# A change to a kernel

A Trainium2 kernel in Tile for eight cores. Each change is traced through the code before it is run; then its result is given, and at the end why.

## The inputs

From the reference program:

~~~python
kernel_name = 'mk_sandwich_d1_jaxref_r4_60825c'
~~~

The reference program's inputs, by name, type and shape, before any split over the cores:

~~~text
L0_attn_hidden_states: bfloat16 [4, 1024, 512]
L0_attn_Wq: bfloat16 [2048, 512]
L0_attn_bq: bfloat16 [2048]
L0_attn_Wk: bfloat16 [512, 512]
L0_attn_bk: bfloat16 [512]
L0_attn_Wv: bfloat16 [512, 512]
L0_attn_bv: bfloat16 [512]
L0_attn_Wo: bfloat16 [512, 2048]
L0_ffn_gate_w: bfloat16 [32, 512]
L0_ffn_bias_corr: bfloat16 [32]
L0_ffn_up_w: bfloat16 [32, 256, 512]
L0_ffn_down_w: bfloat16 [32, 512, 256]
L0_ffn_shared_up_w: bfloat16 [1024, 512]
L0_ffn_shared_down_w: bfloat16 [512, 1024]
~~~

## The kernel

This version passes the check below.

~~~python
import contextlib
import numpy as np
import concourse.bass as bass
import concourse.tile as tile
from concourse import mybir
from concourse.libnrt import PhysicalAddress, get_dma_mask_from_physical, logical_to_physical_core_id
F = mybir.dt.float32
B = mybir.dt.bfloat16
U32 = mybir.dt.uint32
A = mybir.AluOpType
AF = mybir.ActivationFunctionType
X = mybir.AxisListType.X
PSUM = bass.MemoryType.PSUM
POOL = mybir.EngineType.Pool
GROUPS = [list(range(8))]
PAD = -(2.0 ** 99)
HIT = -(2.0 ** 100)
def input_shard_spec():
    c8 = ("core_a", "core_b", "hbm")
    return {
        "L0_attn_hidden_states": (("core_a", "core_b"), "hbm", None),
        "L0_attn_Wq": (c8, None),
        "L0_attn_Wk": (c8, None),
        "L0_attn_Wv": (c8, None),
        "L0_attn_Wo": (None, c8),
        "L0_ffn_up_w": (c8, None, None),
        "L0_ffn_down_w": (c8, None, None),
        "L0_ffn_shared_up_w": (c8, None),
        "L0_ffn_shared_down_w": (None, c8),
    }
def _phys(arm, rank):
    return logical_to_physical_core_id(arm.logical - arm.logical % 8 + rank)
def _mask(arm, src, dst):
    return get_dma_mask_from_physical(_phys(arm, src), _phys(arm, dst))
def _send(cc, arm, dst_rank, out_ap, in_ap, sem):
    pa = PhysicalAddress.from_phys(_phys(arm, dst_rank))
    cc.remote_dma(out_ap, in_ap, remote_sem=sem, pid=pa.pnc, routing_id=pa.rid,
                  dma_engine_mask=_mask(arm, arm.logical % 8, dst_rank))
def _constants():
    p = np.arange(128)
    e, rt = p // 32, p % 32
    c = {}
    c["ident"] = np.eye(128)
    c["tri"] = (p[:, None] <= p[None, :])
    same = e[:, None] == e[None, :]
    c["pre"] = same & (rt[:, None] < rt[None, :])
    c["inc"] = same & (rt[:, None] <= rt[None, :])
    c["iota"] = np.tile(np.arange(256)[None, :], (128, 1))
    c["row"] = 128 * rt[:, None]
    cb = np.concatenate([np.asarray(v, np.float32) for v in c.values()], 1)
    cols, off = {}, 0
    for k, v in c.items():
        cols[k] = (off, v.shape[1])
        off += v.shape[1]
    f = {}
    f["slot"] = p[:, None] + 128 * np.arange(2)[None, :]
    f["trash"] = 3968.0 + p[:, None] + 128 * (np.arange(8)[None, :] % 2)
    cf = np.concatenate([np.asarray(v, np.float32) for v in f.values()], 1)
    off = 0
    for k, v in f.items():
        cols[k] = (off, v.shape[1])
        off += v.shape[1]
    return cb, cf, cols
def kernel(tc, ins, outs):
    import ml_dtypes
    nc = tc.nc
    V = nc.vector
    i = {k[3:]: v[tuple(slice(None) for _ in v.shape)] for k, v in ins.items()}
    out = outs[0][:, :, :]
    xin = i["attn_hidden_states"]
    cb_, cf_, ccol = _constants()
    ctb = nc.inline_tensor(cb_.astype(ml_dtypes.bfloat16), name="ctb")
    ctf = nc.inline_tensor(cf_, name="ctf")
    xg = nc.dram_tensor("xg", [4096, 512], B)
    dense = nc.dram_tensor("dense", [4096 + 256, 512], B)
    with contextlib.ExitStack() as st:
        sb = st.enter_context(tc.tile_pool(name="sb", bufs=1))
        wk = st.enter_context(tc.tile_pool(name="wk", bufs=2))
        ps = st.enter_context(tc.tile_pool(name="ps", bufs=1, space=PSUM))
        def trp():
            return ps.tile([128, 8, 128], B, name="tr", tag="mm", bufs=4)
        def mmp(shape):
            return ps.tile(shape, F, name="mm", tag="mm", bufs=4)
        def pair(which):
            return ps.tile([128, 2, 512], F, name="pr" + which, tag="pr" + which)
        def after(dma, ins):
            tc.add_manual_dep(dma.ins, ins.ins.name,
                              mybir.DependencyInfo(mybir.DependencyClass.Sync, mybir.DependencyReason.DATA),
                              reason="the send takes the DMA engines first")
        def transpose8(blocks, dst, eng):
            tp = trp()
            for n, b_ in enumerate(blocks):
                nc.tensor.transpose(tp[:, n, :], b_, ident)
            n = len(blocks)
            if eng == "a":
                nc.scalar.copy(dst, tp[:, 0:n, :])
            else:
                V.tensor_copy(dst, tp[:, 0:n, :])
        nc.scalar.preload_act_table_set("natural_log_exp_and_others")
        x = sb.tile([128, 4, 512], B, name="x")
        cst = sb.tile([128, cb_.shape[1]], B, name="cst")
        csf = sb.tile([128, cf_.shape[1]], F, name="csf")
        early = sb.tile([128, 16384], B, name="early", tag="FIN")
        def part_of(o, cnt, pat=None, **kw):
            ap = early[:, o:o + cnt]
            return ap.rearrange(pat, **kw) if pat else ap
        xnT = part_of(0, 2048, "p (a f) -> p a f", a=4)
        wkvn = part_of(2048, 1024, "p (n f) -> p n f", n=2)
        wkvs = part_of(3072, 512)
        wkv = part_of(6144, 4096, "p (r f) -> p r f", r=8)
        wqs = part_of(10240, 1024)
        won = part_of(11264, 1024, "p (a f) -> p a f", a=4)
        sun = part_of(12288, 512)
        sdn = part_of(12800, 512, "p (a f) -> p a f", a=4)
        wqn = part_of(13312, 1024, "p (a f) -> p a f", a=2)
        xT = part_of(14336, 2048, "p (t a f) -> p t a f", t=4, a=4)
        eun = sb.tile([128, 4, 2, 512], B, name="eun", tag="HS")
        edn = sb.tile([128, 4, 4, 256], B, name="edn", tag="YE")
        ld = nc.sync.dma_start
        la = nc.scalar.dma_start
        ld(out=cst[:, 0:128], in_=ctb[:, 0:128])
        for n, name in enumerate(("attn_Wk", "attn_Wv")):
            la(out=wkvn[0:64, n, :], in_=i[name])
        for t in range(4):
            ld(out=x[:, t, :], in_=xin[0, t * 128:(t + 1) * 128, :])
        ld(out=wqn, in_=i["attn_Wq"].rearrange("(h p) c -> p h c", p=128))
        gwn = sb.tile([32, 512], B, name="gwn")
        la(out=gwn[:], in_=i["ffn_gate_w"])
        brow = sb.tile([2, 1024], B, name="brow")
        V.memset(brow[:, 0:512], 1.0)
        bqn = sb.tile([16, 128], B, name="bqn")
        gbr = sb.tile([1, 32], B, name="gbr")
        nc.gpsimd.dma_start(out=brow[0:1, 0:512], in_=i["attn_bk"].unsqueeze(0))
        nc.gpsimd.dma_start(out=brow[0:1, 512:1024], in_=i["attn_bv"].unsqueeze(0))
        ld(out=won, in_=i["attn_Wo"].rearrange("(o p) e -> p o e", p=128))
        ld(out=sun, in_=i["ffn_shared_up_w"])
        ld(out=sdn, in_=i["ffn_shared_down_w"].rearrange("(o p) e -> p o e", p=128))
        nc.gpsimd.dma_start(out=bqn[:], in_=i["attn_bq"].rearrange("(h d) -> h d", d=128))
        nc.gpsimd.dma_start(out=gbr[:], in_=i["ffn_bias_corr"].unsqueeze(0))
        ld(out=cst[:, 128:], in_=ctb[:, 128:])
        ld(out=csf[:], in_=ctf[:])
        zero = sb.tile([128, 544], B, name="zero")
        nc.gpsimd.memset(zero[:], 0.0)
        def C(name):
            o, n = ccol[name]
            return (csf if name in ("slot", "trash") else cst)[:, o:o + n]
        ident = C("ident")
        iota = C("iota")
        ones = sb.tile([128, 128], B, name="ones")
        V.memset(ones[:], 1.0)
        def const(v, name):
            t_ = sb.tile([128, 1], F, name=name)
            V.memset(t_[:], v)
            return t_
        eps5, eps6, neg1, one = const(1e-5, "eps5"), const(1e-6, "eps6"), const(-1.0, "neg1"), const(1.0, "one")
        def ln_stats(src, name, mv=None):
            s6 = wk.tile([128, 6], F, name=name + "6", tag="s6")
            V.bn_stats(s6[:], src)
            if mv is None:
                mv = wk.tile([128, 2], F, name=name + "mv", tag="mv")[:]
            V.bn_aggr(mv, s6[:])
            rs = wk.tile([128, 1], F, name=name + "rs", tag="rs", bufs=4)
            nc.scalar.activation(rs[:], mv[:, 1:2], AF.Ln, bias=eps5[:])
            nc.scalar.activation(rs[:], rs[:], AF.Exp, scale=-0.5)
            return mv, rs
        st.enter_context(tc.manual_schedule(engines={mybir.EngineType.PE, mybir.EngineType.Activation, mybir.EngineType.DVE, POOL}))
        xn = sb.tile([128, 4, 512], B, name="xn", tag="N")
        mvx = sb.tile([128, 4, 2], F, name="mvx")
        big = sb.tile([128, 16384], B, name="big", tag="BIG")
        sqT = big[:, 0:8192].rearrange("p (h f) -> p h f", h=16)
        wqT = big[:, 8192:16384].rearrange("p (h c f) -> p h c f", h=16, c=4)
        wqd = big[:, 8192:16384].rearrange("p (r f) -> p r f", r=8)
        def xn_turn(t, eng):
            transpose8([xn[:, t, cc * 128:cc * 128 + 128] for cc in range(4)], xnT[:, :, t * 128:t * 128 + 128], eng)
        tp = trp()
        for n in range(2):
            for cc in range(4):
                nc.tensor.transpose(tp[:, n * 4 + cc, 0:64], wkvn[0:64, n, cc * 128:cc * 128 + 128], ident[0:64, 0:64])
        nc.scalar.copy(wkvs.rearrange("p (a f) -> p a f", a=8), tp[:, :, 0:64])
        with tc.collective(replica_groups=GROUPS, shared_outs=[wkv], sems=1, stream="wkv") as cc_:
            (s0,) = cc_.sems
            inc = cc_.remote_dma_broadcast_einops(wkv, wkvs, remote_sem=s0, repeat="R p f -> S p R f")
            cc_.wait_inc(s0, inc, acquire=[wkv])
        def ln1(t):
            _, rs = ln_stats(x[:, t, :], f"l1{t}", mvx[:, t, :])
            return lambda: V.tensor_scalar(xn[:, t, :], x[:, t, :], mvx[:, t, 0:1], rs[:], A.subtract, A.mult)
        turn = [ln1(0), ln1(1)]
        turn[0]()
        turn[1]()
        transpose8([wqn[:, h, cc * 128:cc * 128 + 128] for h in range(2) for cc in range(4)],
                   wqs.rearrange("p (h f) -> p h f", f=128), "a")
        with tc.collective(replica_groups=GROUPS, shared_outs=[wqd], sems=1, stream="wq") as cc_:
            (s0,) = cc_.sems
            inc = cc_.remote_dma_broadcast_einops(wqd, wqs, remote_sem=s0, repeat="R p f -> S p R f")
            wq_sent = cc_.last_trigger
            cc_.wait_inc(s0, inc, acquire=[wqd])
        after(ld(out=eun[:], in_=i["ffn_up_w"].rearrange("e (h p) d -> p e h d", p=128)), wq_sent)
        after(ld(out=edn[:], in_=i["ffn_down_w"].rearrange("e (o p) h -> p e o h", p=128)), wq_sent)
        turn = [ln1(2), ln1(3)]
        turn[0]()
        turn[1]()
        xn_turn(0, "a")
        xn_turn(1, "a")
        gwp = trp()
        for cc in range(4):
            nc.tensor.transpose(gwp[:, cc, 0:32], gwn[:, cc * 128:cc * 128 + 128], ident[0:32, 0:32])
        gwT = sb.tile([128, 4, 32], B, name="gwT")
        V.tensor_copy(gwT[:], gwp[:, 0:4, 0:32])
        bvp = mmp([128, 512])
        nc.tensor.matmul(bvp[:], lhsT=ones[0:1, :], rhs=brow[0:1, 512:1024], start=True, stop=True)
        bvb = sb.tile([128, 4, 128], F, name="bvb")
        nc.scalar.copy(bvb[:].rearrange("p g e -> p (g e)"), bvp[:])
        bqp = trp()
        nc.tensor.transpose(bqp[:, 0, 0:16], bqn[:], ident[0:16, 0:16])
        bq = sb.tile([128, 16], F, name="bq")
        bq1 = sb.tile([128, 16], F, name="bq1")
        V.tensor_copy(bq[:], bqp[:, 0, 0:16])
        V.tensor_scalar(bq1[:], bq[:], 1.0, None, A.add)
        xn_turn(2, "a")
        xn_turn(3, "v")
        wonp = sb.tile([128, 2, 4, 128], B, name="wonp")
        for a in range(2):
            for hh in range(2):
                for c in range(2):
                    nc.gpsimd.tensor_copy(wonp[:, a, :, 64 * c + 32 * hh:64 * c + 32 * hh + 32],
                                          won[:, :, 128 * hh + 64 * a + 32 * c:128 * hh + 64 * a + 32 * c + 32])
        def wkvT(n, cc):
            return wkv[:, :, n * 256 + cc * 64:n * 256 + cc * 64 + 64]
        sk = sb.tile([128, 4, 512], B, name="sk", tag="S")
        vx = sb.tile([128, 4, 4, 129], B, name="vx", tag="T")
        nc.gpsimd.memset(vx[:, :, :, 128:129], 1.0)
        for t in range(4):
            kp = mmp([128, 512])
            for cc in range(4):
                nc.tensor.matmul(kp[:], lhsT=xnT[:, cc, t * 128:t * 128 + 128], rhs=wkvT(0, cc), start=cc == 0, stop=False)
            nc.tensor.matmul(kp[:], lhsT=ones[0:2, :], rhs=brow[:, 0:512], start=False, stop=True)
            ek = wk.tile([128, 512], B, name="ek", tag="em")
            nc.scalar.activation(ek[:], kp[:], AF.Exp, bias=neg1[:])
            V.scalar_tensor_tensor(out=sk[:, t, :], in0=ek[:], scalar=1.0, in1=kp[:], op0=A.min, op1=A.max)
            vp = mmp([128, 512])
            for cc in range(4):
                nc.tensor.matmul(vp[:], lhsT=xnT[:, cc, t * 128:t * 128 + 128], rhs=wkvT(1, cc), start=cc == 0, stop=cc == 3)
            V.tensor_tensor(vx[:, t, :, 0:128], vp[:].rearrange("p (g e) -> p g e", g=4), bvb[:], A.add)
        def woT(h):
            return wst[:, h // 2, (h % 2) * 512:(h % 2) * 512 + 512]
        def wg(h):
            return wst[:, h // 2, 1024 + (h % 2) * 64:1024 + (h % 2) * 64 + 64]
        def suT(hb, cc):
            return sst[:, hb, cc * 128:cc * 128 + 128]
        def sdT(hb):
            return sst[:, hb, 512:1024]
        kv = sb.tile([128, 4, 129], B, name="kv")
        ksb = sb.tile([128, 4, 32], B, name="ksb")
        def qhead(h):
            qp = mmp([128, 512])
            for cc in range(4):
                nc.tensor.matmul(qp[:], lhsT=wqT[:, h, cc, :], rhs=xnT[:, cc, :], start=cc == 0, stop=cc == 3)
            eq = wk.tile([128, 512], B, name="eq", tag="eq", bufs=3)
            nc.scalar.activation(eq[:], qp[:], AF.Exp, bias=bq[:, h:h + 1])
            em = wk.tile([128, 512], B, name="em", tag="em")
            V.tensor_scalar(em[:], eq[:], 1.0, None, A.min)
            V.scalar_tensor_tensor(out=sqT[:, h, :], in0=qp[:], scalar=bq1[:, h:h + 1], in1=em[:], op0=A.add, op1=A.max)
        rr = {}
        def norm(j):
            np_ = pair("n")[:, 0, :]
            for q4 in range(4):
                nc.tensor.matmul(np_[32 * q4:32 * q4 + 32, :], lhsT=ksb[:, j // 2, :], rhs=sqT[:, 2 * j + q4 % 2, :],
                                 start=True, stop=True, tile_position=(0, 32 * q4))
            r = rr[j] = wk.tile([128, 512], F, name="r", tag="r")
            nc.scalar.activation(r[:], np_, AF.Ln, bias=eps6[:])
            nc.scalar.activation(r[:], r[:], AF.Exp, scale=-1.0)
        def attend(j):
            ap_ = pair("a")
            for a in range(2):
                for q4 in range(4):
                    c0 = 64 * a + 32 * (q4 // 2)
                    nc.tensor.matmul(ap_[32 * q4:32 * q4 + 32, a, :], lhsT=kv[:, j // 2, c0:c0 + 32], rhs=sqT[:, 2 * j + q4 % 2, :],
                                     start=True, stop=True, tile_position=(0, 32 * q4))
            V.tensor_tensor(sqT[:, 2 * j:2 * j + 2, :], ap_[:], rr[j][:].unsqueeze(1).broadcast_to([128, 2, 512]), A.mult)
        zps = {}
        def proj(t, heads=range(16)):
            if t not in zps:
                zps[t] = (mmp([128, 512])[:], mmp([128, 64])[:]) if t == 0 else (lambda q: (q[:, 0, :], q[:, 1, 0:64]))(pair("na"[t % 2]))
            z, lz = zps[t]
            for h in heads:
                at = sqT[:, h, t * 128:t * 128 + 128]
                nc.tensor.matmul(z, lhsT=at, rhs=woT(h), start=h == 0, stop=h == 15)
                nc.tensor.matmul(lz, lhsT=at, rhs=wg(h), start=h == 0, stop=h == 15)
        gbg = sb.tile([128, 2, 32], F, name="gbg")
        gb, ngs = gbg[:, 0, :], gbg[:, 1, :]
        lx = sb.tile([128, 4, 32], F, name="lx")
        def gate_terms():
            gbp = mmp([128, 2, 32])
            nc.tensor.matmul(gbp[:, 0, :], lhsT=ones[0:1, :], rhs=gbr[:], start=True, stop=True)
            for cc in range(4):
                nc.tensor.matmul(gbp[:, 1, :], lhsT=ones[:], rhs=gwT[:, cc, :], start=cc == 0, stop=cc == 3)
            V.tensor_copy(gb, gbp[:, 0, :])
            V.tensor_scalar(ngs, gbp[:, 1, :], -1.0, None, A.mult)
            lxp = mmp([128, 4, 32])
            for t in range(4):
                for cc in range(4):
                    nc.tensor.matmul(lxp[:, t, :], lhsT=xT[:, t, cc, :], rhs=gwT[:, cc, :], start=cc == 0, stop=cc == 3)
            V.tensor_copy(lx[:], lxp[:])
        qhead(0)
        qhead(1)
        kvs = sb.tile([128, 516], B, name="kvs")
        for g2 in range(2):
            kvp = mmp([128, 2, 129])
            for gg in range(2):
                g = g2 * 2 + gg
                for t in range(4):
                    nc.tensor.matmul(kvp[:, gg, :], lhsT=sk[:, t, g * 128:g * 128 + 128], rhs=vx[:, t, g, :], start=t == 0, stop=t == 3)
            if g2:
                V.tensor_copy(kvs[:, g2 * 258:g2 * 258 + 258], kvp[:].rearrange("p g e -> p (g e)"))
            else:
                nc.scalar.copy(kvs[:, g2 * 258:g2 * 258 + 258], kvp[:].rearrange("p g e -> p (g e)"))
        kvr = sb.tile([128, 516], B, name="kvr")
        with tc.collective(replica_groups=GROUPS, shared_outs=[kvr[:]], sems=1, stream="kv") as cc_:
            (s0,) = cc_.sems
            for arm in tc.SwitchCoreId([POOL], n=128):
                r_ = arm.logical % 8
                _send(cc_, arm, r_ ^ 1, kvr[:], kvs[:], s0)
                cc_.wait_inc(s0, _mask(arm, r_ ^ 1, r_).bit_count(), acquire=[kvr[:]])
        wst = sb.tile([128, 8, 1152], B, name="wst", tag="WO")
        sst = sb.tile([128, 8, 1024], B, name="sst")
        wos = sb.tile([128, 1152], B, name="wos")
        sos = sb.tile([128, 1024], B, name="sos")
        transpose8([wonp[:, h, ob, :] for h in range(2) for ob in range(4)],
                   wos[:, 0:1024].rearrange("p (h f) -> p h f", f=128), "v")
        transpose8([sun[:, cc * 128:cc * 128 + 128] for cc in range(4)] + [sdn[:, ob, :] for ob in range(4)],
                   sos[:].rearrange("p (h f) -> p h f", f=128), "a")
        wgp = mmp([128, 2, 32])
        for h in range(2):
            for ob in range(4):
                nc.tensor.matmul(wgp[:, h, :], lhsT=wonp[:, h, ob, :], rhs=gwT[:, ob, :], start=ob == 0, stop=ob == 3)
        wgo = wos[:, 1024:1152].rearrange("p (h a f) -> p h a f", h=2, a=2)
        V.tensor_copy(wgo[:, :, 0, :], wgp[:])
        V.tensor_tensor(wgo[:, :, 1, :], wgp[:], wgo[:, :, 0, :], A.subtract)
        with tc.collective(replica_groups=GROUPS, shared_outs=[wst[:]], sems=1, stream="wo") as cc_:
            (s0,) = cc_.sems
            inc = cc_.remote_dma_broadcast_einops(wst[:], wos[:], remote_sem=s0, repeat="R p f -> S p R f")
            cc_.wait_inc(s0, inc, acquire=[wst[:]])
        with tc.collective(replica_groups=GROUPS, shared_outs=[sst[:]], sems=1, stream="sh") as cc_:
            (s0,) = cc_.sems
            inc = cc_.remote_dma_broadcast_einops(sst[:], sos[:], remote_sem=s0, repeat="R p f -> S p R f")
            wo_sent = cc_.last_trigger
            cc_.wait_inc(s0, inc, acquire=[sst[:]])
        dflat = dense[:, :].rearrange("(a b) c -> a (b c)", b=34).rearrange("a (n f) -> a n f", n=32)
        for n in range(4):
            after(ld(out=dflat[:, 8 * n:8 * n + 8, :], in_=zero[:].unsqueeze(1).broadcast_to([128, 8, 544])), wo_sent)
        for j in range(8):
            if j == 1:
                V.tensor_tensor(kv[:].rearrange("p g e -> p (g e)"), kvs[:], kvr[:], A.add)
                V.tensor_copy(ksb[:], kv[:, :, 128:129].broadcast_to([128, 4, 32]))
            if j > 0:
                qhead(2 * j)
                qhead(2 * j + 1)
            if j > 1:
                attend(j - 2)
            if j > 0:
                norm(j - 1)
        for t in (0, 2):
            transpose8([x[:, t + k, cc * 128:cc * 128 + 128] for k in range(2) for cc in range(4)],
                       xT[:, t:t + 2].rearrange("p t a f -> p (t a) f"), "a")
        proj(0, range(0, 4))
        attend(6)
        norm(7)
        gate_terms()
        proj(0, range(4, 10))
        attend(7)
        proj(0, range(10, 14))
        x1 = sb.tile([128, 4, 512], F, name="x1")
        x1n = sb.tile([128, 4, 512], B, name="x1n", tag="S")
        x1T = sb.tile([128, 4, 512], B, name="x1T", tag="T")
        mall = sb.tile([128, 32, 4], B, name="mall")
        wall = sb.tile([128, 32, 4], B, name="wall")
        gsp = sb.tile([128, 4, 12], F, name="gsp")
        mkp = sb.tile([128, 4, 36], F, name="mkp")
        m8 = sb.tile([128, 2, 4, 8], F, name="m8")
        nc.gpsimd.memset(gsp[:], PAD)
        nc.gpsimd.memset(mkp[:], PAD)
        nc.gpsimd.memset(mkp[:, :, 32:33], HIT)
        scp = sb.tile([128, 4, 33], F, name="scp")
        nc.gpsimd.memset(scp[:, :, 32:33], 1e-20)
        cs = sb.tile([128, 4], F, name="cs")
        xgp = xg[:, :].rearrange("(r t p) c -> t r p c", r=8, t=4)
        def norms(t):
            zp, lz = zps[t]
            u = x1[:, t, :]
            s6 = wk.tile([128, 6], F, name=f"s6{t}", tag="s6")
            V.bn_stats(s6[:], zp)
            yield
            mv = wk.tile([128, 2], F, name=f"mv{t}", tag="mva")
            V.bn_aggr(mv[:], s6[:])
            rs = wk.tile([128, 1], F, name=f"rsa{t}", tag="rsa")
            nc.scalar.activation(rs[:], mv[:, 1:2], AF.Ln, bias=eps5[:])
            nc.scalar.activation(rs[:], rs[:], AF.Exp, scale=-0.5)
            yield
            V.scalar_tensor_tensor(out=u, in0=zp, scalar=rs[:], in1=x[:, t, :], op0=A.mult, op1=A.add)
            V.tensor_tensor(cs[:, t:t + 1], mv[:, 0:1], rs[:], A.mult)
            yield
            nmu = wk.tile([128, 1], F, name="nmu", tag="nmu")
            V.scalar_tensor_tensor(out=nmu[:], in0=cs[:, t:t + 1], scalar=-1.0, in1=mvx[:, t, 0:1], op0=A.mult, op1=A.subtract)
            sq = wk.tile([128, 512], B, name="sq", tag="eq", bufs=3)
            rs2 = wk.tile([128, 1], F, name=f"rsb{t}", tag="rsb")
            nc.scalar.activation(sq[:], u, AF.Square, bias=nmu[:], accum_out=rs2[:])
            nc.scalar.activation(rs2[:], rs2[:], AF.Ln, scale=1.0 / 512, bias=eps5[:])
            nc.scalar.activation(rs2[:], rs2[:], AF.Exp, scale=-0.5)
            lg = wk.tile([128, 32], F, name="lg", tag="lg")
            V.scalar_tensor_tensor(out=lg[:], in0=lz[:, 0:32], scalar=rs[:], in1=lx[:, t, :], op0=A.mult, op1=A.add)
            yield
            V.scalar_tensor_tensor(out=lg[:], in0=lz[:, 32:64], scalar=rs[:], in1=lg[:], op0=A.mult, op1=A.add)
            yield
            V.scalar_tensor_tensor(out=lg[:], in0=ngs, scalar=nmu[:], in1=lg[:], op0=A.mult, op1=A.subtract)
            sc = scp[:, t, 0:32]
            nc.scalar.activation(sc, lg[:], AF.Exp, scale=rs2[:])
            nc.scalar.activation(sc, sc, AF.Ln, bias=one[:])
            nc.scalar.activation(sc, sc, AF.Exp, scale=-1.0)
            yield
            nr = wk.tile([128, 1], F, name="nr", tag="nr")
            V.tensor_tensor(nr[:], nmu[:], rs2[:], A.mult)
            nc.scalar.activation(x1n[:, t, :], u, AF.Identity, scale=rs2[:], bias=nr[:])
            yield
        def route(t0):
            tt = slice(t0, t0 + 2)
            sc = scp[:, tt, 0:32]
            scc = wk.tile([128, 2, 32], F, name="scc", tag="scc")
            V.tensor_tensor(scc[:], sc, gb.unsqueeze(1).broadcast_to([128, 2, 32]), A.add)
            yield
            v4 = scc[:].rearrange("p t (g k) -> p (t g) k", k=4)
            mx = wk.tile([128, 16, 2], F, name="mx", tag="mx")
            sm = wk.tile([128, 16, 2], F, name="sm", tag="sm")
            V.tensor_tensor(mx[:], v4[:, :, 0:2], v4[:, :, 2:4], A.max)
            V.tensor_tensor(sm[:], v4[:, :, 0:2], v4[:, :, 2:4], A.add)
            yield
            ga = wk.tile([128, 16], F, name="ga", tag="ga")
            gm = wk.tile([128, 16], F, name="gm", tag="gm")
            V.tensor_tensor(ga[:], mx[:, :, 0], mx[:, :, 1], A.add)
            V.tensor_tensor(gm[:], sm[:, :, 0], sm[:, :, 1], A.max)
            yield
            V.tensor_tensor(gsp[:, tt, 0:8], ga[:].rearrange("p (t g) -> p t g", g=8), gm[:].rearrange("p (t g) -> p t g", g=8), A.max)
            yield
            for t in (t0, t0 + 1):
                V.max(m8[:, 0, t, :], gsp[:, t, :])
            yield
            V.memset(m8[:, 0, tt, 4:8], PAD)
            yield
            gr = wk.tile([128, 2, 12], F, name="gr", tag="gr")
            for t in (t0, t0 + 1):
                V.match_replace(gr[:, t - t0, :], m8[:, 0, t, :], gsp[:, t, :], HIT)
            yield
            for t in (t0, t0 + 1):
                V.scalar_tensor_tensor(out=mkp[:, t, 0:32].rearrange("p (g k) -> p g k", k=4),
                                       in0=gr[:, t - t0, 0:8].unsqueeze(2).broadcast_to([128, 8, 4]), scalar=HIT,
                                       in1=v4[:, 8 * (t - t0):8 * (t - t0) + 8], op0=A.is_equal, op1=A.mult)
            yield
            for t in (t0, t0 + 1):
                V.max(m8[:, 1, t, :], mkp[:, t, :])
            yield
            V.memset(m8[:, 1, tt, 4:8], PAD)
            yield
            mr = wk.tile([128, 2, 36], F, name="mr", tag="mr")
            for t in (t0, t0 + 1):
                V.match_replace(mr[:, t - t0, :], m8[:, 1, t, :], mkp[:, t, :], HIT)
            yield
            w = wk.tile([128, 2, 33], F, name="w", tag="w")
            ss = wk.tile([128, 2, 2], F, name="ss", tag="ss")
            for t in (t0, t0 + 1):
                V.scalar_tensor_tensor(out=w[:, t - t0, :], in0=mr[:, t - t0, 0:33], scalar=HIT, in1=scp[:, t, :],
                                       op0=A.is_equal, op1=A.mult, accum_out=ss[:, t - t0, 0:1])
            V.tensor_scalar(mall[:, :, tt], mr[:, :, 0:32].rearrange("p t e -> p e t"), HIT, None, A.is_equal)
            yield
            V.reciprocal(ss[:, :, 1], ss[:, :, 0])
            yield
            V.scalar_tensor_tensor(out=wall[:, :, tt].rearrange("p e t -> p t e"), in0=w[:, :, 0:32], scalar=2.5,
                                   in1=ss[:, :, 1:2].broadcast_to([128, 2, 32]), op0=A.mult, op1=A.mult)
            yield
        def together(*gens):
            gens = list(gens)
            while gens:
                for g in list(gens):
                    if next(g, gens) is gens:
                        gens.remove(g)
        def zipped(first, second):
            for _ in first:
                next(second, None)
        def spread(cc_, a):
            inc = cc_.remote_dma_broadcast_einops(xgp[a], x1n[:, a, :], remote_sem=cc_.sems[a], repeat="R p f -> S R p f", exact_deps=True)
            cc_.wait_inc(cc_.sems[a], inc, acquire=[xgp[a]])
        euT = sb.tile([128, 4, 2, 4, 128], B, name="euT")
        edT = sb.tile([128, 4, 2, 512], B, name="edT")
        xx = sb.tile([128, 8192], B, name="xx", tag="WO")
        xe = xx[:, 0:4096].rearrange("p (s f) -> p s f", s=8)
        xeT = xx[:, 4096:8192].rearrange("p (e c f) -> p e c f", e=4, c=4)
        hs = sb.tile([128, 8, 512], B, name="hs", tag="HS")
        def blocks(n):
            e = n // 2
            tp = trp()
            if n % 2 == 0:
                src = [eun[:, e, hb, cc * 128:cc * 128 + 128] for hb in range(2) for cc in range(4)]
                dst = euT[:, e, :, :, :].rearrange("p h c f -> p (h c) f")
            else:
                src = [edn[:, e, ob, hb * 128:hb * 128 + 128] for hb in range(2) for ob in range(4)]
                dst = edT[:, e, :, :].rearrange("p h (o f) -> p (h o) f", f=128)
            for k, b_ in enumerate(src):
                nc.tensor.transpose(tp[:, k, :], b_, ident)
            return lambda: nc.scalar.copy(dst, tp[:])
        def share_up(hb):
            up = mmp([128, 512])
            for cc in range(4):
                nc.tensor.matmul(up[:], lhsT=suT(hb, cc), rhs=x1T[:, cc, :], start=cc == 0, stop=cc == 3)
            def done():
                rl = wk.tile([128, 512], B, name="rl2", tag="em")
                nc.scalar.activation(rl[:], up[:], AF.Relu)
                V.scalar_tensor_tensor(out=hs[:, hb, :], in0=up[:], scalar=0.0, in1=rl[:], op0=A.max, op1=A.mult)
            return done
        with tc.collective(replica_groups=GROUPS, shared_outs=[xg[:, :]], sems=4, stream="xg") as cc_:
            proj(0, range(14, 16))
            proj(1)
            together(norms(0))
            spread(cc_, 0)
            proj(2)
            together(norms(1))
            spread(cc_, 1)
            r01 = route(0)
            proj(3)
            zipped(norms(2), r01)
            spread(cc_, 2)
            cp_ = [blocks(n) for n in range(4)]
            zipped(norms(3), r01)
            spread(cc_, 3)
        r23 = route(2)
        for n in range(4):
            cp_[n]()
            if n < 2:
                cp_.append(blocks(4 + n))
        together(r01, r23)
        cwp = mmp([128, 2, 128])
        nc.tensor.matmul(cwp[:, 0, :], lhsT=mall[:].rearrange("p e t -> p (e t)"), rhs=C("tri"), start=True, stop=True)
        nc.tensor.matmul(cwp[:, 1, :], lhsT=wall[:].rearrange("p e t -> p (e t)"), rhs=ident, start=True, stop=True)
        cw = sb.tile([128, 2, 128], B, name="cw")
        V.tensor_copy(cw[:], cwp[:])
        win = sb.tile([128, 2, 128], B, name="win")
        with tc.collective(replica_groups=GROUPS, shared_outs=[win[:]], sems=1, stream="wt") as cc_:
            (s0,) = cc_.sems
            inc = cc_.remote_dma_broadcast_einops(win[:].rearrange("p a f -> p (a f)"), cw[:].rearrange("p a f -> p (a f)"), remote_sem=s0,
                                                  rearrange="R (S e t) f -> S (e R t) f", sizes=dict(e=4, t=4))
            cc_.wait_inc(s0, inc, acquire=[win[:]])
        cin, wsl = win[:, 0, :], win[:, 1, :]
        cpp = mmp([128, 2])
        nc.tensor.matmul(cpp[:, 0:1], lhsT=C("pre"), rhs=cin[:, 127:128], start=True, stop=True)
        nc.tensor.matmul(cpp[:, 1:2], lhsT=C("inc"), rhs=cin[:, 127:128], start=True, stop=True)
        cpi = sb.tile([128, 2], F, name="cpi")
        V.tensor_copy(cpi[:], cpp[:])
        oa = sb.tile([128, 256], B, name="oa")
        oh = sb.tile([128, 256], B, name="oh")
        cpb = sb.tile([128, 128], B, name="cpb")
        nc.scalar.activation(cpb[:], ones[:], AF.Copy, scale=cpi[:, 0:1])
        V.tensor_scalar(oa[:], iota, cpi[:, 1:2], None, A.is_ge)
        V.scalar_tensor_tensor(out=oh[:], in0=iota, scalar=cpi[:, 0:1], in1=oa[:], op0=A.is_ge, op1=A.subtract)
        for n in range(4, 6):
            cp_[n]()
        il = sb.tile([128, 8], F, name="il")
        gidx = sb.tile([128, 8], U32, name="gidx")
        def ohs(s):
            e, hf = s // 2, s % 2
            return oh[32 * e:32 * e + 32, hf * 128:hf * 128 + 128], slice(32 * e, 32 * e + 32)
        part = sb.tile([128, 4, 8, 512], B, name="part", tag="BIG")
        dv = dense[0:4096, :].rearrange("(s t p) c -> t s p c", s=8, t=4)
        fin = early[:].rearrange("p (r f) -> p r f", r=8)
        rs_block = contextlib.ExitStack()
        rs = rs_block.enter_context(tc.collective(replica_groups=GROUPS, shared_outs=[part[:], fin[:, 1:8, :]], sems=8, stream="rs"))
        for e in range(4):
            gp = mmp([128, 2, 129])
            for hf in range(2):
                l_, pr = ohs(2 * e + hf)
                tp_ = (pr.start, 0)
                nc.tensor.matmul(gp[:, hf, 0:128], lhsT=l_, rhs=cin[pr, :], start=True, stop=False, tile_position=tp_)
                nc.tensor.matmul(gp[:, hf, 0:128], lhsT=l_, rhs=cpb[pr, :], start=False, stop=True, tile_position=tp_)
                nc.tensor.matmul(gp[:, hf, 128:129], lhsT=l_, rhs=C("row")[pr, :], start=True, stop=True, tile_position=tp_)
            for hf in range(2):
                s = 2 * e + hf
                j1 = wk.tile([128, 128], B, name="j1", tag="j1")
                V.tensor_scalar(j1[:], gp[:, hf, 0:128], C("slot")[:, hf:hf + 1], 0.0, A.is_le, A.add, accum_out=il[:, s:s + 1])
            s2 = slice(2 * e, 2 * e + 2)
            V.tensor_tensor(gidx[:, s2], il[:, s2], gp[:, :, 128], A.add)
            for s in (2 * e, 2 * e + 1):
                nc.gpsimd.indirect_dma_start(out=xe[:, s, :], out_offset=None, in_=xg[:, :],
                                             in_offset=bass.IndirectOffsetOnAxis(ap=gidx[:, s:s + 1], axis=0))
        gqs = [pair("n"), pair("a")]
        def gq(s):
            return gqs[s // 4][:, s // 2 % 2, s % 2 * 128:s % 2 * 128 + 128]
        for s in range(8):
            l_, pr = ohs(s)
            nc.tensor.matmul(gq(s), lhsT=l_, rhs=wsl[pr, :], start=True, stop=True, tile_position=(pr.start, 0))
        for n in range(6, 8):
            blocks(n)()
        def x1_turn(t):
            transpose8([x1n[:, t, cc * 128:cc * 128 + 128] for cc in range(4)], x1T[:, :, t * 128:t * 128 + 128], "a")
        ws = sb.tile([128, 8], F, name="ws")
        inv = sb.tile([128, 8], F, name="inv")
        sidx = sb.tile([128, 8], U32, name="sidx")
        def weights(e):
            for s in (2 * e, 2 * e + 1):
                j2 = wk.tile([128, 128], F, name="j2", tag="j2")
                V.scalar_tensor_tensor(out=j2[:], in0=iota[:, 0:128], scalar=il[:, s:s + 1], in1=gq(s), op0=A.is_equal, op1=A.mult, accum_out=ws[:, s:s + 1])
        ht = sb.tile([128, 4, 2, 256], B, name="ht", tag="N")
        ye = sb.tile([128, 8, 512], B, name="ye", tag="YE")
        def fetch(e):
            for hf in range(2):
                transpose8([xe[:, e * 2 + hf, cc * 128:cc * 128 + 128] for cc in range(4)],
                           xeT[:, e, :, hf * 128:hf * 128 + 128], "va"[hf])
        def up_e(e):
            hp = mmp([128, 2, 256])
            for hb in range(2):
                for cc in range(4):
                    nc.tensor.matmul(hp[:, hb, :], lhsT=euT[:, e, hb, cc, :], rhs=xeT[:, e, cc, :], start=cc == 0, stop=cc == 3)
            rl = wk.tile([128, 2, 256], B, name="rl", tag="em")
            nc.scalar.activation(rl[:], hp[:], AF.Relu)
            V.scalar_tensor_tensor(out=ht[:, e, :, :], in0=hp[:], scalar=0.0, in1=rl[:], op0=A.max, op1=A.mult)
        def down_e(e):
            yp = pair("na"[e % 2])
            first = None
            for hf in range(2):
                s = e * 2 + hf
                for hb in range(2):
                    nc.tensor.matmul(yp[:, hf, :], lhsT=ht[:, e, hb, hf * 128:hf * 128 + 128], rhs=edT[:, e, hb, :], start=hb == 0, stop=hb == 1)
            for hf in range(2):
                s = e * 2 + hf
                if hf:
                    V.tensor_scalar(ye[:, s, :], yp[:, hf, :], ws[:, s:s + 1], None, A.mult)
                else:
                    nc.scalar.activation(ye[:, s, :], yp[:, hf, :], AF.Copy, scale=ws[:, s:s + 1])
                sc_ = nc.gpsimd.indirect_dma_start(out=dense[:, :], out_offset=bass.IndirectOffsetOnAxis(ap=sidx[:, s:s + 1], axis=0),
                                                   in_=ye[:, s, :], in_offset=None, compute_op=A.add)
                if hf:
                    tc.declare_no_dep(sc_.ins, first.ins, reason="the two halves of an expert hold different tokens")
                first = sc_
        for e in range(4):
            weights(e)
        V.tensor_scalar(inv[:], il[:], 128.0, None, A.is_ge)
        V.tensor_tensor(inv[:], inv[:], C("trash"), A.mult)
        V.tensor_tensor(sidx[:], inv[:], gidx[:], A.add)
        fetch(0)
        x1_turn(0)
        x1_turn(1)
        up_e(0)
        x1_turn(2)
        x1_turn(3)
        fetch(1)
        down_e(0)
        sup = share_up(0)
        up_e(1)
        sup()
        fetch(2)
        down_e(1)
        sup = share_up(1)
        up_e(2)
        sup()
        sup = share_up(2)
        fetch(3)
        down_e(2)
        sup()
        sup = share_up(3)
        up_e(3)
        sup()
        sup = share_up(4)
        down_e(3)
        sup()
        for hb in range(5, 8):
            share_up(hb)()
        sps = []
        def share_down(t):
            sps.append(mmp([128, 512])[:])
            for hb in range(8):
                nc.tensor.matmul(sps[t], lhsT=hs[:, hb, t * 128:t * 128 + 128], rhs=sdT(hb), start=hb == 0, stop=False)
        for t in range(3):
            share_down(t)
        for a in range(4):
            inc = rs.remote_dma_broadcast_einops(part[:, a], dv[a], remote_sem=rs.sems[a], rearrange="R S p f -> S p R f")
            rs.wait_inc(rs.sems[a], inc, acquire=[part[:, a]])
        ov = out.rearrange("b s c -> (b s) c").rearrange("(r t p) c -> t p r c", t=4, p=128)
        for t in range(4):
            if t == 1:
                share_down(3)
            sp = sps[t]
            for r_ in range(8):
                nc.tensor.matmul(sp, lhsT=ident, rhs=part[:, t, r_, :], start=False, stop=r_ == 7)
            mv, rsf = ln_stats(sp, f"l4{t}")
            nm = wk.tile([128, 1], F, name="nm", tag="nm")
            V.tensor_tensor(nm[:], mv[:, 0:1], rsf[:], A.mult)
            zz = wk.tile([128, 512], F, name="zz", tag="r")
            V.scalar_tensor_tensor(out=zz[:], in0=sp, scalar=rsf[:], in1=x1[:, t, :], op0=A.mult, op1=A.add)
            V.scalar_tensor_tensor(out=nm[:], in0=nm[:], scalar=-1.0, in1=cs[:, t:t + 1], op0=A.mult, op1=A.subtract)
            cols = slice(t * 512, t * 512 + 512)
            nc.scalar.activation(fin[:, 0, cols], zz[:], AF.Identity, bias=nm[:])
            for arm in tc.SwitchCoreId([POOL], n=128):
                r_ = arm.logical % 8
                if r_:
                    _send(rs, arm, 0, fin[:, r_, cols], fin[:, 0, cols], rs.sems[4 + t])
                else:
                    if t == 0:
                        rs.wait_entry_barrier(synchronizes=[fin[:, 1:8, :]])
                    rs.wait_inc(rs.sems[4 + t], sum(_mask(arm, k, 0).bit_count() for k in range(1, 8)), acquire=[fin[:, 1:8, cols]])
            for arm in tc.SwitchCoreId([mybir.EngineType.SP], n=128):
                if arm.logical % 8 == 0:
                    nc.sync.dma_start(out=ov[t], in_=fin[:, :, cols])
        rs_block.close()
~~~

## The check

Each version is built for the chip and then run in the instruction-level simulator with its race detector on. The run must end, and the outputs must be finite and agree with the reference within bounds. A version can fail by a data race, a semaphore race, a deadlock, NaN or inf, wrong values, a read of memory that it has not written, or a refusal by the build. The simulator fills memory that was never written with NaN and refuses most reads of bytes that still belong to an earlier tile. Tile gives a tile its slot at its first write; tiles of one tag take their slots in the order in which the code first writes them, while other ready work may be reordered; a deadlock over slots is found when the kernel is built. The race detector takes semaphore waits and drains, with what follows from them, as order. Queue order serves between TensorE's matmuls and transposes, except in the row-tile case below; on another engine it does not order a compute instruction's write after an earlier compute instruction's read, whatever the distance. It also counts as data races, when nothing orders them, two engines on one PSUM bank and 32-partition quadrant, reads included; two matmuls from different row tiles of one tiling mode into one bank and quadrant; and two Pool instructions in which different Q7 cores both read or both write the same 16 partitions, the cores being counted from each operand's start partition. A wait on an engine's compute instruction covers its earlier compute instructions. Most reads of SBUF or PSUM bytes last written under another tensor's name are refused, padding included.

## Change 1, to the kernel above

~~~diff
--- before.py
+++ after.py
@@ -148,6 +148,8 @@
         iota = C("iota")
         ones = sb.tile([128, 128], B, name="ones")
         V.memset(ones[:], 1.0)
+        wu = sb.tile([128, 512], B, name="wu")
+        V.memset(wu[:], 0.0)
         def const(v, name):
             t_ = sb.tile([128, 1], F, name=name)
             V.memset(t_[:], v)
@@ -177,6 +179,11 @@
             for cc in range(4):
                 nc.tensor.transpose(tp[:, n * 4 + cc, 0:64], wkvn[0:64, n, cc * 128:cc * 128 + 128], ident[0:64, 0:64])
         nc.scalar.copy(wkvs.rearrange("p (a f) -> p a f", a=8), tp[:, :, 0:64])
+        def warm(n):
+            wp = pair("n")
+            for _ in range(n):
+                nc.tensor.matmul(wp[:, 0, :], lhsT=ones[:], rhs=wu[:], start=True, stop=True)
+        warm(4)
         with tc.collective(replica_groups=GROUPS, shared_outs=[wkv], sems=1, stream="wkv") as cc_:
             (s0,) = cc_.sems
             inc = cc_.remote_dma_broadcast_einops(wkv, wkvs, remote_sem=s0, repeat="R p f -> S p R f")
@@ -216,6 +223,7 @@
         bq1 = sb.tile([128, 16], F, name="bq1")
         V.tensor_copy(bq[:], bqp[:, 0, 0:16])
         V.tensor_scalar(bq1[:], bq[:], 1.0, None, A.add)
+        warm(2)
         xn_turn(2, "a")
         xn_turn(3, "v")
         wonp = sb.tile([128, 2, 4, 128], B, name="wonp")
@@ -492,7 +500,7 @@
         xx = sb.tile([128, 8192], B, name="xx", tag="WO")
         xe = xx[:, 0:4096].rearrange("p (s f) -> p s f", s=8)
         xeT = xx[:, 4096:8192].rearrange("p (e c f) -> p e c f", e=4, c=4)
-        hs = sb.tile([128, 8, 512], B, name="hs", tag="HS")
+        hs = sb.tile([128, 8, 512], B, name="hs")
         def blocks(n):
             e = n // 2
             tp = trp()
@@ -505,6 +513,12 @@
             for k, b_ in enumerate(src):
                 nc.tensor.transpose(tp[:, k, :], b_, ident)
             return lambda: nc.scalar.copy(dst, tp[:])
+        def x1_turn(t, k):
+            tp = trp()
+            for c8 in range(4 * k):
+                nc.tensor.transpose(tp[:, c8, :], x1n[:, t + c8 // 4, c8 % 4 * 128:c8 % 4 * 128 + 128], ident)
+            return lambda: nc.scalar.copy(x1T[:, :, t * 128:(t + k) * 128].rearrange("p c (t f) -> p t c f", t=k),
+                                          tp[:, 0:4 * k, :].rearrange("p (t c) f -> p t c f", t=k))
         def share_up(hb):
             up = mmp([128, 512])
             for cc in range(4):
@@ -526,14 +540,20 @@
             proj(3)
             zipped(norms(2), r01)
             spread(cc_, 2)
-            cp_ = [blocks(n) for n in range(4)]
-            zipped(norms(3), r01)
+            cp_ = [blocks(0)]
+            early_turns = [x1_turn(0, 2), x1_turn(2, 1)]
+            cp_.append(blocks(1))
+            for k, _ in enumerate(norms(3)):
+                next(r01, None)
+                if k == 1:
+                    for done in early_turns:
+                        done()
             spread(cc_, 3)
+            x1_turn(3, 1)()
+        sup = [share_up(0)]
         r23 = route(2)
-        for n in range(4):
-            cp_[n]()
-            if n < 2:
-                cp_.append(blocks(4 + n))
+        cp_[0]()
+        cp_[1]()
         together(r01, r23)
         cwp = mmp([128, 2, 128])
         nc.tensor.matmul(cwp[:, 0, :], lhsT=mall[:].rearrange("p e t -> p (e t)"), rhs=C("tri"), start=True, stop=True)
@@ -546,6 +566,10 @@
             inc = cc_.remote_dma_broadcast_einops(win[:].rearrange("p a f -> p (a f)"), cw[:].rearrange("p a f -> p (a f)"), remote_sem=s0,
                                                   rearrange="R (S e t) f -> S (e R t) f", sizes=dict(e=4, t=4))
             cc_.wait_inc(s0, inc, acquire=[win[:]])
+        sup[0]()
+        cp_ = [blocks(2), blocks(3)]
+        cp_[0]()
+        cp_[1]()
         cin, wsl = win[:, 0, :], win[:, 1, :]
         cpp = mmp([128, 2])
         nc.tensor.matmul(cpp[:, 0:1], lhsT=C("pre"), rhs=cin[:, 127:128], start=True, stop=True)
@@ -558,8 +582,7 @@
         nc.scalar.activation(cpb[:], ones[:], AF.Copy, scale=cpi[:, 0:1])
         V.tensor_scalar(oa[:], iota, cpi[:, 1:2], None, A.is_ge)
         V.scalar_tensor_tensor(out=oh[:], in0=iota, scalar=cpi[:, 0:1], in1=oa[:], op0=A.is_ge, op1=A.subtract)
-        for n in range(4, 6):
-            cp_[n]()
+        sup = [share_up(1)]
         il = sb.tile([128, 8], F, name="il")
         gidx = sb.tile([128, 8], U32, name="gidx")
         def ohs(s):
@@ -569,7 +592,7 @@
         dv = dense[0:4096, :].rearrange("(s t p) c -> t s p c", s=8, t=4)
         fin = early[:].rearrange("p (r f) -> p r f", r=8)
         rs_block = contextlib.ExitStack()
-        rs = rs_block.enter_context(tc.collective(replica_groups=GROUPS, shared_outs=[part[:], fin[:, 1:8, :]], sems=8, stream="rs"))
+        rs = rs_block.enter_context(tc.collective(replica_groups=GROUPS, shared_outs=[part[:], fin[:, 1:8, :]], sems=9, stream="rs"))
         for e in range(4):
             gp = mmp([128, 2, 129])
             for hf in range(2):
@@ -587,16 +610,16 @@
             for s in (2 * e, 2 * e + 1):
                 nc.gpsimd.indirect_dma_start(out=xe[:, s, :], out_offset=None, in_=xg[:, :],
                                              in_offset=bass.IndirectOffsetOnAxis(ap=gidx[:, s:s + 1], axis=0))
+            if e == 0:
+                sup[0]()
         gqs = [pair("n"), pair("a")]
         def gq(s):
             return gqs[s // 4][:, s // 2 % 2, s % 2 * 128:s % 2 * 128 + 128]
         for s in range(8):
             l_, pr = ohs(s)
             nc.tensor.matmul(gq(s), lhsT=l_, rhs=wsl[pr, :], start=True, stop=True, tile_position=(pr.start, 0))
-        for n in range(6, 8):
+        for n in range(4, 8):
             blocks(n)()
-        def x1_turn(t):
-            transpose8([x1n[:, t, cc * 128:cc * 128 + 128] for cc in range(4)], x1T[:, :, t * 128:t * 128 + 128], "a")
         ws = sb.tile([128, 8], F, name="ws")
         inv = sb.tile([128, 8], F, name="inv")
         sidx = sb.tile([128, 8], U32, name="sidx")
@@ -642,32 +665,26 @@
         V.tensor_tensor(inv[:], inv[:], C("trash"), A.mult)
         V.tensor_tensor(sidx[:], inv[:], gidx[:], A.add)
         fetch(0)
-        x1_turn(0)
-        x1_turn(1)
+        sup = share_up(2)
         up_e(0)
-        x1_turn(2)
-        x1_turn(3)
+        sup()
         fetch(1)
         down_e(0)
-        sup = share_up(0)
         up_e(1)
-        sup()
+        sup = share_up(3)
         fetch(2)
         down_e(1)
-        sup = share_up(1)
+        sup()
         up_e(2)
-        sup()
-        sup = share_up(2)
+        sup = share_up(4)
         fetch(3)
         down_e(2)
         sup()
-        sup = share_up(3)
         up_e(3)
-        sup()
-        sup = share_up(4)
+        sup = share_up(5)
         down_e(3)
         sup()
-        for hb in range(5, 8):
+        for hb in range(6, 8):
             share_up(hb)()
         sps = []
         def share_down(t):
@@ -677,7 +694,7 @@
         for t in range(3):
             share_down(t)
         for a in range(4):
-            inc = rs.remote_dma_broadcast_einops(part[:, a], dv[a], remote_sem=rs.sems[a], rearrange="R S p f -> S p R f")
+            inc = rs.remote_dma_broadcast_einops(part[:, a], dv[a], remote_sem=rs.sems[a], rearrange="R S p f -> S p R f", local_sem=rs.sems[8])
             rs.wait_inc(rs.sems[a], inc, acquire=[part[:, a]])
         ov = out.rearrange("b s c -> (b s) c").rearrange("(r t p) c -> t p r c", t=4, p=128)
         for t in range(4):
@@ -705,4 +722,5 @@
             for arm in tc.SwitchCoreId([mybir.EngineType.SP], n=128):
                 if arm.logical % 8 == 0:
                     nc.sync.dma_start(out=ov[t], in_=fin[:, :, cols])
+        rs.wait_inc(rs.sems[8], 4 * nc.gpsimd.remote_dma_broadcast_local_sem_inc, acquire_for_writing=[dense[:, :]], block_collective=True)
         rs_block.close()
~~~

### Trace

**Step 1. The hunks, in order.**
- `wu` is a new [128,512] bf16 tile, 1 KiB per partition, zeroed on VectorE.
- `warm(n)` takes `pair("n")` (tag `prn`, one slot, two banks) and writes bank half 0. It is called with 4 after the `wkvs` copy and with 2 before `xn_turn(2)`.
- `hs` leaves tag `HS` and gets its own 8 KiB.
- `x1_turn(t, k)` is new: one `mm` bank, and it returns its ScalarE copy as a closure.
- In the xg block, `blocks(0)`, two turns, `blocks(1)`, then `norms(3)` with the turn copies at k == 1, then `x1_turn(3, 1)()`.
- `share_up(0)` precedes `route(2)`. Its `done`, then `blocks(2)` and `blocks(3)`, follow the `wt` collective.
- `share_up(1)` precedes the gather loop and closes at e == 0.
- `blocks(4..7)` follow the `gq` matmuls.
- The tail reorders `share_up(2..7)`.
- `rs` has 9 semaphores; `sems[8]` is the local semaphore of four broadcasts, with one wait at the end.

**Step 2. Does SBUF still fit?** Large slots in bytes:
- `early` 32768, `big`/`part` 32768, `wst`/`xx` 18432, `sst` 16384.
- `eun`, `edn`/`ye`, `x1`, `euT`, `edT` and `hs`: 6 × 8192 = 49152.
- `x`, `xn`/`ht`, `sk`/`x1n`: 12288; `vx`/`x1T` 4128.

That makes 165920. The remaining `sb` tiles, `wu` included and rounded to 32 bytes, come to about 25.2 kB: `wos` 2304, `sos`, `brow`, `bvb` and `wonp` at 2048 each, `cst` 1568, and smaller ones. Pool `wk` takes about 13.8 kB, mainly `r` 4096, `eq` 3072 and `em` 2048. The sum is about 204.9 kB. The Trainium skill's SBUF page gives about 208 KiB usable, 212992 bytes. Roughly 8 kB is left, outside the 5 KiB zone.

**Step 3. Are the warm matmuls legal and ordered?** `matmul(wp[:, 0, :], lhsT=ones[:], rhs=wu[:], start=True, stop=True)` has K = 128, M = 128, N = 512 and fp32 output, which is one bank. `V.memset(ones[:], 1.0)` and `V.memset(wu[:], 0.0)` write every operand byte first. The tile has no reader, so its release depends only on TensorE. The next `prn` tile is the second `warm`, then `norm(0)`. That one uses `tile_position=(0, 32 * q4)` with K = 128: column tiles, with row start 0 throughout. Every pair starts at row 0, so queue order serves. `norm` writes all four quadrants of the bank with `start=True` before the `Ln` reads it, so no warm value survives.

**Step 4. Is x1T right?** For `x1_turn(0, 2)`, c8 runs 0..7. c8 = 0 transposes `x1n[:, 0, 0:128]`, c8 = 3 takes tile 0 columns 384:512, c8 = 4 takes `x1n[:, 1, 0:128]`, and c8 = 7 takes tile 1 columns 384:512. The source view is [128, t=2, c=4, 128]. The destination view of `x1T[:, :, 0:256]` is also p t c f, so block (t, c) lands at `x1T[:, c, t*128:]`. That is the layout `share_up` reads. `x1_turn(2, 1)` fills columns 256:384 and `x1_turn(3, 1)` fills 384:512, so all 512 are covered. The tile holds 8 × 128 bf16, exactly 2 KiB. Each output run is 128 elements, even and word-aligned, which suits the skill's rule for 2-byte transposes. The slots of tags `S` and `T` were held by `sk` and `vx`, last read in the `kvp` matmuls, long before.

**Step 5. Is x1n written in time?** `zipped(norms(2), r01)` exhausts `norms(2)`, including its `x1n` activation, before the turns are issued. `norms(3)` yields seven times, k = 0..6. At k = 1 the copies enter ScalarE after the `rs` Exp; their transposes need only tiles 0..2. `x1_turn(3, 1)` comes after the loop ends. `r01` is advanced once per trip, as `zipped` did. Neither engine waits on its own later work here.

**Step 6. Do the four `mm` slots deadlock?** After `norms(0)` frees `z` and `lz`, TensorE fills four: `blocks(0)`, turn(0,2), turn(2,1), `blocks(1)`. ScalarE copies the two turns at k = 1, freeing two. `x1_turn(3, 1)` is a fifth allocation, while `blocks(0)` and `blocks(1)` stay held until `cp_[0]()` and `cp_[1]()`, which ScalarE runs later. With strict rotation it would need `blocks(0)`'s slot, and ScalarE would stand at the turn's own copy before reaching `cp_[0]()`: a cycle. Tile, however, allocates from a pool of free slots, and a turn's slot is free. So it proceeds. This is the tightest place.

Next, `share_up(0)` takes a third slot beside `blocks(0)` and `blocks(1)`. `cp_[0]` and `cp_[1]` free two, `cwp` takes one, VectorE frees it, and `sup[0]()` frees the share bank. `blocks(2)` and `blocks(3)` then take two and are copied before `cpb`. `cpp`, `share_up(1)` and `gp` for e = 0 hold at most three. `sup[0]()` runs at e = 0, so later `gp` tiles have room.

**Step 7. The tail's slots.** The deepest case is `share_up(3)` or `share_up(4)` beside two `fetch` transposes: three slots. `down_e` uses the pairs. `share_up(5)` is closed before 6 and 7. The `hb` values used are 0, 1, 2, 3, 4, 5, 6, 7, each once, so all of `hs` is written before `share_down`. `em` tiles are made inside the closures, so ScalarE and VectorE meet them in matching order.

**Step 8. Weights and row tiles.** `blocks(0..3)` finish before `up_e(0)` and `up_e(1)`, and `blocks(4..7)` finish after `gq` but before every `up_e`. `ye` first writes `edn`'s slot in `down_e(0)`, after all `blocks`. `hs` no longer overlays `eun`, which matters because `share_up(0)` and `share_up(1)` now write `hs` while `eun` is still to be read by `blocks(2)`, `blocks(4)` and `blocks(6)`. `gp` uses row tiles 32e; a reused `mm` bank always had a ScalarE or VectorE reader that waited for the earlier matmul, so the row-tile change is ordered by a wait. `sst` is acquired by the POOL wait of stream `sh`, issued before the xg block.

**Step 9. The local semaphore.** Each of the four broadcasts raises `sems[8]` locally; remote counts use `sems[a]`, 0..3, and the sends use 4..7. The list has 9 entries, so index 8 exists. The only wait is for `4 * nc.gpsimd.remote_dma_broadcast_local_sem_inc`, the whole total, so mixed partial completions cannot satisfy it early. It sits outside the core switch, so all eight cores run it. The bodies behind `local_sem`, `acquire_for_writing` and `block_collective` are not shown. No later write of `dense` exists in the kernel, and broadcast source data is ordered as before through `dv[a]`.

**Step 10. Weighing.** No certain fault was found. The riskiest new access is the fifth `mm` tile in `x1_turn(3, 1)()`, closed by allocation from the free pool after the copies at `if k == 1`. Second is the early `hs` write, closed by `hs = sb.tile([128, 8, 512], B, name="hs")`. The forecast is a pass, with residual risk of a slot deadlock or of the unseen semaphore bookkeeping.

Verdict before the run: it passes the check (chance of passing: 79 in 100).

### Result

The version passed the check.

## Why change 1 passed

A near version deadlocked:

~~~text
concourse.bass_interp.DeadlockException: Deadlock detected!
Tile hs_1067 (needed by I-1410, InstTensorScalarPtr from kernel.py::529) is waiting for a slot of tag 'HS' of pool 'sb' (bufs=1); all of that tag's slots are held by eun_108.
If the tiles on a line above must be live at the same time, raise bufs= for their tag or give some of them another tag.
Core 0, ins I-1435, InstTensorCopy from kernel.py::578 deadlocked waiting for instruction I-1410, InstTensorScalarPtr from kernel.py::529 to start in instruction I-1435
Core 0, ins I-1439, InstActivation from kernel.py::582 deadlocked waiting for instruction I-1435, InstTensorCopy from kernel.py::578 to complete in instruction I-1439
[cut]
~~~

From that version to this one:

~~~diff
--- before.py
+++ after.py
@@ -501,5 +501,5 @@
         xe = xx[:, 0:4096].rearrange("p (s f) -> p s f", s=8)
         xeT = xx[:, 4096:8192].rearrange("p (e c f) -> p e c f", e=4, c=4)
-        hs = sb.tile([128, 8, 512], B, name="hs", tag="HS")
+        hs = sb.tile([128, 8, 512], B, name="hs")
         def blocks(n):
             e = n // 2
~~~

The line is `hs = sb.tile([128, 8, 512], B, name="hs")`. The change moves the first write of `hs` forward: `sup[0]()` now runs right after the `wt` collective, while `blocks(2)`, `blocks(4)` and `blocks(6)` still have to read `eun`. The rule, from the message and the stated slot behaviour, is that a tile of a one-slot tag waits at its first write until the earlier tile is released.

The near version keeps `tag="HS"` and differs in that line only. Its message says `hs_1067` waits for the slot that `eun_108` holds, needed by I-1410, likely the `V.scalar_tensor_tensor` of `share_up(0)`. I-1435 (likely the `cpi` copy) stands behind it on VectorE, and I-1439 (likely `cpb`) needs I-1435. The `gp` matmuls read `cpb` and precede `blocks(4)` and `blocks(6)` on TensorE, so `eun` is never released. That last link is read from the code, since the message is cut.

In the kernel before the change the shared tag was safe, because every `blocks` call preceded `share_up(0)`.

The own slot costs 8192 bytes. The total is about 204.9 kB, under the roughly 208 KiB (212992 bytes) that the skill's SBUF page gives as usable.

On a chip. No chip run of this version is shown, and a pass in the simulator leaves that open.

The trace in hindsight. The forecast was right. Step 8 decided it: `hs` no longer overlays `eun`, still to be read by `blocks(2)`, `blocks(4)` and `blocks(6)`. It did not follow the cycle through `cpi` and `gp`, and step 10 ranked this second, behind the fifth `mm` tile.

Step 8 is false in "acquired by the POOL wait of stream `sh`": that `wait_inc` lacks `block_collective=True`, so it executes nothing and holds no engine. The later reads of `sst` in `share_up` wait for the count.

Step 7 is false in calling three slots the deepest case of the tail: `share_down(0)` to `share_down(2)` hold three `mm` banks, and `share_down(3)`, which the change leaves as it was, can take the fourth while `sps[0]` is still being read. All four slots can then be in use, but no fifth tile is needed.

Step 6 rested on allocation from free slots; the pass settles that no slot deadlock occurs there. Step 9 left the bodies behind `local_sem` and `block_collective` open; the pass settles the simulator's side only.

To carry over. When the first write of a tile is moved earlier, list every remaining reader of the earlier tile in its one-slot tag; if one of them sits, on any engine, behind work that has to wait for the moved write, move that reader ahead of the write, or raise `bufs=` or give the tile another tag and find the space for it.
